# Transformer block: causal grouped-query attention between two gated feed-forward layers

A Trainium2 kernel in Tile, and a series of changes to it. Each change is traced through the code, then its result is given.

The kernel processes 2048 rows of 512 channels as 16 tiles of 128 rows: a first gated feed-forward layer, causal grouped-query attention over eight key groups, and a second gated feed-forward layer. The main loop walks 128 units of (half, group, batch, row tile), and `pre` and `part_a` of unit n + 1 are traced ahead of `part_b`, `extra` and `part_c` of unit n. TensorE multiplies float32r high and low parts into PSUM, VectorE and ScalarE take the results out, GpSimd does arithmetic in SBUF only, and the sync queue moves data. Rows of batches 2 and 3 wait in `x1_d`, and row tiles 0 to 7, called rows below, are parked in `base_d` and `z_d` until the final loop. Order comes from the traced dependences between reads and writes of tiles and from the slots of each tag, which are reused once every access to the earlier tile has ended.

## The inputs

The reference program's inputs, by name, type and shape:

~~~text
L0_attn_x: float32 [4, 512, 512]
L0_attn_Wq: float32 [512, 4096]
L0_attn_Wk: float32 [512, 1024]
L0_attn_Wv: float32 [512, 1024]
L0_attn_Wo: float32 [4096, 512]
L0_attn_bo: float32 [512]
L0_ffn_Wq: float32 [64, 512]
L0_ffn_Wr: float32 [48, 64]
L0_ffn_aux_keys: float32 [128, 64]
L0_ffn_aux_values: float32 [128, 512]
L0_ffn_Wvd: float32 [32, 512]
L0_ffn_Wvu: float32 [512, 32]
L0_ffn_Wu1: float32 [128, 512]
L0_ffn_bu1: float32 [128]
L0_ffn_Wu2: float32 [1, 128]
L0_ffn_bu2: float32 [1]
L0_ffn_gate_w1: float32 []
L0_ffn_gate_bias: float32 []
L0_ffn_log_rel: float32 [128]
~~~

## The kernel

This version passes the check below.

~~~python
import math
from contextlib import ExitStack
import numpy as np
import concourse.bass as bass
import concourse.tile as tile
from concourse import mybir
from concourse.masks import make_identity
from concourse._compat import with_exitstack
F32 = mybir.dt.float32
F32R = mybir.dt.float32r
AF = mybir.ActivationFunctionType
ALU = mybir.AluOpType
AX = mybir.AxisListType
P = 128
B, T, C = 4, 512, 512
H, G, D = 32, 8, 128
REP = H // G
NT = B * T // P
TPB = T // P
NCH = C // P
BOT, RDIM, NSLOT, VB = 64, 48, 128, 32
EPS = 1e-5
NEG = -3.0e38
BIG = 3.0e38
GELU_C = 2.0 * math.sqrt(2.0 / math.pi)
QK = D ** -0.5
@with_exitstack
def block_kernel(ctx: ExitStack, tc: tile.TileContext, a: dict, out: bass.AP):
    nc = tc.nc
    V, S, PL, PE, SY = nc.vector, nc.scalar, nc.gpsimd, nc.tensor, nc.sync
    cp = ctx.enter_context(tc.tile_pool(name="cp", bufs=1))
    sp = ctx.enter_context(tc.tile_pool(name="sp", bufs=2))
    pp = ctx.enter_context(tc.tile_pool(name="pp", bufs=2, space=bass.MemoryType.PSUM))
    dp = ctx.enter_context(tc.tile_pool(name="dp", bufs=1, space=bass.MemoryType.DRAM))
    S.preload_act_table_set("natural_log_exp_and_others")
    def ps(tag, bufs, name):
        return pp.tile([P, 512], F32, tag=tag, bufs=bufs, name=name)
    def ps_proj(name):
        return ps("pj", 2, name)
    def ps_t(name):
        return ps("pt", 2, name)
    def const(name, shape, src=None, dt=F32):
        t = cp.tile(shape, dt, tag=name, name=name)
        if src is not None:
            SY.dma_start(t, src)
        return t
    acc = {}
    def acc_tile(t):
        acc[t] = sp.tile([P, C], F32, tag="acc", bufs=10, name=f"acc{t}")
        return acc[t]
    x_ap = a["x"]
    def xrow(ap, t):
        return ap[t * P : (t + 1) * P, :]
    ident = const("ident", [P, P])
    make_identity(nc, ident)
    mv1 = const("mv1", [P, NT, 2])
    negm1 = const("negm1", [P, NT])
    r1 = const("r1", [P, NT])
    nv1 = const("nv1", [P, NT])
    ln1 = const("ln1", [P, NT])
    gt1 = const("gt1", [P, NT])
    mv3 = const("mv3", [P, NT, 2])
    r3 = const("r3", [P, NT])
    nv3 = const("nv3", [P, NT])
    ln3 = const("ln3", [P, NT])
    gt3 = const("gt3", [P, NT])
    def bn(x_tile, mv):
        st = sp.tile([P, 6], F32, tag="st6", bufs=3, name="st6")
        V.bn_stats(st, x_tile)
        V.bn_aggr(mv, st)
    def rstd(var, mean, r, negm, k):
        ve = sp.tile([P, k], F32, tag="ve", bufs=2, name="ve")
        y = sp.tile([P, k], F32, tag="yy", bufs=2, name="yy")
        w = sp.tile([P, k], F32, tag="yw", bufs=2, name="yw")
        V.tensor_scalar_add(ve, var, EPS)
        S.activation(y, ve, AF.Ln)
        S.activation(y, y, AF.Exp, scale=-0.5)
        V.tensor_mul(w, y, y)
        V.tensor_mul(w, w, ve)
        V.tensor_scalar(w, w, -0.5, 1.5, ALU.mult, ALU.add)
        V.tensor_mul(r, y, w)
        V.tensor_scalar_mul(negm, mean, -1.0)
    for t in range(NT):
        xt = acc_tile(t) if t < 2 * TPB else sp.tile([P, C], F32, tag="xl", bufs=2, name=f"xs{t}")
        SY.dma_start(xt, xrow(x_ap, t))
        bn(xt, mv1[:, t, :])
        if t % 4 == 3:
            s = slice(t - 3, t + 1)
            rstd(mv1[:, s, 1], mv1[:, s, 0], r1[:, s], negm1[:, s], 4)
    fw = const("fw", [P, NCH, 192], a["fw"])
    wr = const("wr", [RDIM, BOT], a["wr"])
    wrt = const("wrt", [BOT, RDIM], a["wrt"])
    kt = const("kt", [BOT, NSLOT], a["kt"])
    lr = const("lr", [P, NSLOT], a["lr"].partition_broadcast(P))
    bu1 = const("bu1", [P, P], a["bu1"].partition_broadcast(P))
    wu2 = const("wu2", [P, P], a["wu2"].partition_broadcast(P))
    nbu2 = const("nbu2", [P, 1], a["bu2"].partition_broadcast(P))
    ngw1 = const("ngw1", [P, 1], a["gw1"].partition_broadcast(P))
    ngb = const("ngb", [P, 1], a["gb"].partition_broadcast(P))
    bo = const("bo", [P, C], a["bo"].partition_broadcast(P))
    cos = const("cos", [P, T], a["cos"])
    sin = const("sin", [P, T], a["sin"])
    mask = const("mask", [P, T], a["mask"])
    for c_ in (nbu2, ngw1, ngb):
        V.tensor_scalar_mul(c_, c_, -1.0)
    ones = const("ones", [P, P])
    V.memset(ones, 1.0 / (B * T))
    gm = const("gm", [BOT, 2 * NSLOT])
    p0 = ps_t("p_rk")
    PE.matmul(p0[:RDIM, :NSLOT], wrt, kt, start=True, stop=True)
    rkt = sp.tile([P, NSLOT], F32, tag="fs0", bufs=2, name="rkt")
    V.tensor_copy(rkt[:RDIM], p0[:RDIM, :NSLOT])
    p1 = ps_t("p_g")
    PE.matmul(p1[:BOT, :NSLOT], wr, rkt[:RDIM], start=True, stop=True)
    V.tensor_scalar_mul(gm[:, :NSLOT], p1[:BOT, :NSLOT], 1.0 / math.sqrt(RDIM))
    V.tensor_scalar_mul(gm[:, NSLOT:], kt, 1.0 / math.sqrt(BOT))
    avt = sp.tile([P, NCH, P], F32, tag="wraw", bufs=2, name="avt")
    wvd = sp.tile([P, NCH, P], F32, tag="wraw", bufs=2, name="wvd")
    SY.dma_start(avt, a["avt"])
    SY.dma_start(wvd, a["wvd"])
    v2 = const("v2", [P, P])
    p2 = ps_t("p_v2")
    for c in range(NCH):
        PE.matmul(p2[:, :P], avt[:, c, :], wvd[:, c, :], start=(c == 0), stop=(c == NCH - 1))
    V.tensor_copy(v2, p2[:, :P])
    wvu = sp.tile([P, C], F32, tag="wraw", bufs=2, name="wvu")
    SY.dma_start(wvu, a["wvu"])
    ws = const("ws", [P, C], None, F32R)
    V.tensor_scalar_mul(wvu, wvu, 0.5)
    V.tensor_copy(ws, wvu)
    for q in (32, 96):
        V.tensor_sub(ws[q : q + 32], wvu[q : q + 32], ws[q : q + 32].bitcast(F32))
    zst = {}
    def ffn_front(t, xt, negm, r, lcol, zpersist):
        h = sp.tile([P, C], F32, tag="h", bufs=2, name=f"h{t}")
        PL.tensor_scalar(h, xt, negm, r, ALU.add, ALU.mult)
        pt = ps_t(f"pht{t}")
        for c in range(NCH):
            PE.transpose(pt[:, c * P : (c + 1) * P], h[:, c * P : (c + 1) * P], ident)
        ht = sp.tile([P, NCH, P], F32, tag="ht", bufs=1, name=f"ht{t}")
        S.copy(ht.rearrange("p c t -> p (c t)"), pt)
        V.scalar_tensor_tensor(xt, h, 0.5, xt, ALU.mult, ALU.add)
        pj = ps_proj(f"pfp{t}")
        for c in range(NCH):
            PE.matmul(pj[:, :192], ht[:, c, :], fw[:, c, :], start=(c == 0), stop=(c == NCH - 1))
        q = sp.tile([P, BOT], F32, tag="fq", bufs=1, name=f"fq{t}")
        S.copy(q, pj[:, :BOT])
        xg = sp.tile([P, P], F32, tag="xg", bufs=2, name=f"xg{t}")
        V.tensor_add(xg, pj[:, BOT:192], bu1)
        pq = ps_t(f"pq{t}")
        PE.transpose(pq[:BOT, :P], q, ident)
        qt = sp.tile([BOT, P], F32, tag="fqt", bufs=1, name=f"fqt{t}")
        S.copy(qt, pq[:BOT, :P])
        pr = ps_t(f"pr{t}")
        PE.matmul(pr[:, : 2 * NSLOT], qt, gm, start=True, stop=True)
        ra = sp.tile([P, 2, NSLOT], F32, tag="ra", bufs=2, name=f"ra{t}")
        V.tensor_add(
            ra,
            pr[:, : 2 * NSLOT].rearrange("p (a n) -> p a n", a=2),
            lr.unsqueeze(1).broadcast_to([P, 2, NSLOT]),
        )
        m8 = sp.tile([P, 8], F32, tag="m8", bufs=2, name=f"m8{t}")
        rp = sp.tile([P, NSLOT], F32, tag="fs0", bufs=2, name=f"rp{t}")
        V.max(m8, ra[:, 0, :])
        V.match_replace(rp, m8, ra[:, 0, :], NEG)
        V.tensor_tensor(rp, rp, ra[:, 0, :], ALU.is_equal)
        V.scalar_tensor_tensor(rp, rp, NEG, ra[:, 1, :], ALU.mult, ALU.add)
        mx = sp.tile([P, 1], F32, tag="mx", bufs=3, name=f"mx{t}")
        V.tensor_reduce(mx, rp, AX.X, ALU.max, negate=True)
        l = sp.tile([P, 1], F32, tag="fl", bufs=3, name=f"fl{t}")
        S.activation(rp, rp, AF.Exp, bias=mx, accum_out=l)
        V.reciprocal(l, l)
        V.tensor_scalar_mul(rp, rp, l)
        pw = ps_t(f"pw{t}")
        PE.transpose(pw[:, :P], rp, ident)
        wt = sp.tile([P, P], F32, tag="wt", bufs=1, name=f"wt{t}")
        S.copy(wt, pw[:, :P])
        pz = ps_t(f"pz{t}")
        PE.matmul(pz[:, :P], v2, wt, start=True, stop=True)
        if zpersist and t >= 2 * TPB:
            z = cp.tile([P, P], F32R, tag=f"z{t}", name=f"z{t}")
        else:
            z = sp.tile([P, P], F32R, tag="zt", bufs=4, name=f"zt{t}")
        S.copy(z, pz[:, :P])
        V.tensor_sub(z[64:128], pz[64:128, :P], z[64:128].bitcast(F32))
        zst[t] = z
        if zpersist and t < 2 * TPB:
            SY.dma_start(xrow(z_d, t), z.bitcast(F32))
        g1 = sp.tile([P, P], F32, tag="g1", bufs=2, name=f"g1{t}")
        S.activation(g1, xg, AF.Square)
        PL.tensor_scalar(g1, g1, 0.044715, 1.0, ALU.mult, ALU.add)
        PL.tensor_mul(g1, g1, xg)
        PL.tensor_scalar(g1, g1, BIG, -54.0, ALU.min, ALU.max)
        S.activation(g1, g1, AF.Exp, scale=-GELU_C)
        PL.tensor_mul(xg, xg, wu2)
        V.tensor_scalar_add(g1, g1, 1.0)
        V.reciprocal(g1, g1)
        g2 = sp.tile([P, P], F32, tag="g2", bufs=1, name=f"g2{t}")
        V.tensor_tensor_reduce(
            out=g2, in0=g1, in1=xg, scale=1.0, scalar=0.0, op0=ALU.mult, op1=ALU.add, accum_out=lcol
        )
    def logvar(var, r, nv):
        vh = sp.tile([P, NT], F32, tag="lv0", bufs=1, name="vh")
        w = sp.tile([P, NT], F32, tag="lv1", bufs=1, name="lvw")
        d = sp.tile([P, NT], F32, tag="lv2", bufs=1, name="lvd")
        e = sp.tile([P, NT], F32, tag="lv3", bufs=1, name="lve")
        V.tensor_mul(vh, r, r)
        V.tensor_mul(vh, vh, var)
        V.tensor_scalar_add(w, vh, 1.0)
        V.tensor_scalar_add(d, w, -1.0)
        S.activation(w, w, AF.Ln)
        V.tensor_scalar(e, d, 0.0, None, ALU.is_equal)
        V.tensor_scalar_max(d, d, 1e-30)
        V.reciprocal(d, d)
        V.tensor_mul(d, d, w)
        V.tensor_add(d, d, e)
        V.tensor_mul(d, d, vh)
        s = sp.tile([P, 1], F32, tag="lvs", bufs=1, name="lvs")
        V.tensor_reduce(s, d, AX.X, ALU.add)
        pm = ps_t("pmean")
        PE.matmul(pm[:, :1], ones, s, start=True, stop=True)
        V.tensor_scalar_add(s, pm[:, :1], 1e-6)
        V.reciprocal(s, s)
        V.tensor_scalar(nv, d, s, 0.5, ALU.mult, ALU.mult)
    def gate(lcols, nv, g, k):
        e = sp.tile([P, k], F32, tag="ge", bufs=2, name="ge")
        V.tensor_scalar(e, lcols, nbu2, -80.0, ALU.subtract, ALU.max)
        S.activation(e, e, AF.Exp, scale=-1.0)
        V.tensor_scalar_add(e, e, 1.0)
        V.reciprocal(e, e)
        V.scalar_tensor_tensor(e, e, 2.5, nv, ALU.mult, ALU.add)
        V.tensor_scalar(e, e, 0.0, 5.0, ALU.max, ALU.min)
        V.tensor_scalar(e, e, -0.5, 1.0 / 1.5, ALU.add, ALU.mult)
        V.tensor_scalar(e, e, 0.0, 1.0, ALU.max, ALU.min)
        V.tensor_scalar(e, e, ngw1, ngb, ALU.mult, ALU.add)
        V.tensor_scalar_min(e, e, 80.0)
        S.activation(e, e, AF.Exp)
        V.tensor_scalar_add(e, e, 1.0)
        V.reciprocal(e, e)
        V.scalar_tensor_tensor(g, e, 0.05, e, ALU.is_ge, ALU.mult)
    def ffn_back(t, xt, gcol):
        po = ps_t(f"pfo{t}")
        PE.matmul(po, zst[t], ws, start=True, stop=True)
        V.scalar_tensor_tensor(xt, po, gcol, xt, ALU.mult, ALU.add)
    xh, xl = {}, {}
    def ln2(t):
        xt = acc[t]
        mv = sp.tile([P, 2], F32, tag="mv2", bufs=2, name=f"mv2{t}")
        bn(xt, mv)
        rr = sp.tile([P, 2], F32, tag="rr2", bufs=2, name=f"rr2{t}")
        rstd(mv[:, 1:2], mv[:, 0:1], rr[:, 0:1], rr[:, 1:2], 1)
        h = sp.tile([P, C], F32, tag="h", bufs=2, name=f"xn{t}")
        PL.tensor_scalar(h, xt, rr[:, 1:2], rr[:, 0:1], ALU.add, ALU.mult)
        PL.tensor_add(xt, xt, bo)
        k = t // 2
        if t % 2 == 0:
            xh[k] = sp.tile([P, NCH, 256], F32R, tag="xh", bufs=4, name=f"xh{k}")
            xl[k] = sp.tile([P, NCH, 256], F32R, tag="xl_", bufs=4, name=f"xl{k}")
        pt = ps_t(f"pxt{t}")
        for c in range(NCH):
            PE.transpose(pt[:, c * P : (c + 1) * P], h[:, c * P : (c + 1) * P], ident)
        pv = pt.rearrange("p (c t) -> p c t", c=NCH)
        o = (t % 2) * P
        S.copy(xh[k][:, :, o : o + P], pv)
        V.tensor_sub(xl[k][:, :, o : o + P], pv, xh[k][:, :, o : o + P].bitcast(F32))
    def split_w(src, tag, bufs, name):
        raw = sp.tile([P, 512], F32, tag="wraw", bufs=2, name=f"raw_{name}")
        SY.dma_start(raw, src)
        w = sp.tile([P, 2, 512], F32R, tag=tag, bufs=bufs, name=name)
        S.copy(w[:, 0, :], raw)
        PL.tensor_sub(w[:, 1, :], raw, w[:, 0, :].bitcast(F32))
        return w
    W = {}
    def load_w(key):
        hf, kind, g, r = key
        nm = f"w{kind}{hf}_{g}_{r}"
        if kind == "k":
            W[key] = split_w(a["wk"][g], "wkv", 2, nm)
        elif kind == "v":
            W[key] = split_w(a["wv"][g], "wkv", 2, nm)
        elif kind == "q":
            W[key] = split_w(a["wq"][g * REP + r], "wq", 4, nm)
        else:
            W[key] = split_w(a["wo"][g * REP + r], "wo", 5, nm)
    def proj(dst, w, k):
        for c in range(NCH):
            wh = w[:, 0, c * P : (c + 1) * P]
            wl = w[:, 1, c * P : (c + 1) * P]
            PE.matmul(dst, wh, xh[k][:, c, :], start=(c == 0), stop=False)
            PE.matmul(dst, wh, xl[k][:, c, :], start=False, stop=False)
            PE.matmul(dst, wl, xh[k][:, c, :], start=False, stop=(c == NCH - 1))
    def rope(pq, ct, st, shape, hi, lo, name):
        t1 = sp.tile([P, 512], F32, tag="rt1", bufs=1, name=f"t1{name}")
        rr = sp.tile([P, 512], F32, tag="rt2", bufs=3, name=f"rr{name}")
        def v(x, o=0, n=P):
            x = x[o : o + n]
            return x.rearrange("p (u t) -> p u t", u=shape) if shape > 1 else x
        def tb(x, o=0, n=P):
            x = x[o : o + n]
            return x.unsqueeze(1).broadcast_to([n, shape, 512 // shape]) if shape > 1 else x
        V.tensor_mul(v(t1), v(pq), tb(ct))
        V.tensor_mul(v(rr, 0, 64), v(pq, 64, 64), tb(st, 64, 64))
        V.tensor_mul(v(rr, 64, 64), v(pq, 0, 64), tb(st, 0, 64))
        PL.tensor_add(rr, rr, t1)
        S.copy(hi, rr)
        PL.tensor_sub(lo, rr, hi.bitcast(F32))
        return rr
    KV = {}
    QQ = {}
    def kv_proj(hf, g, b):
        nm = f"{hf}_{g}_{b}"
        pk = ps_proj(f"pk{nm}")
        for p in range(2):
            proj(pk[:, p * 256 : (p + 1) * 256], W[(hf, "k", g, 0)], b * 2 + p)
        kk = sp.tile([P, 2, 512], F32R, tag="kk", bufs=2, name=f"kk{nm}")
        kr = rope(pk, cos, sin, 1, kk[:, 0, :], kk[:, 1, :], f"k{nm}")
        pv = ps_proj(f"pv{nm}")
        for p in range(2):
            proj(pv[:, p * 256 : (p + 1) * 256], W[(hf, "v", g, 0)], b * 2 + p)
        vt = sp.tile([P, 512], F32, tag="vt", bufs=1, name=f"vt{nm}")
        S.copy(vt, pv)
        pt = ps_t(f"pvt{nm}")
        for j in range(TPB):
            PE.transpose(pt[:, j * P : (j + 1) * P], vt[:, j * P : (j + 1) * P], ident)
        vv = sp.tile([P, 2, 512], F32R, tag="vv", bufs=2, name=f"vv{nm}")
        S.copy(vv[:, 0, :], pt)
        V.tensor_sub(vv[:, 1, :], pt, vv[:, 0, :].bitcast(F32))
        KV[(g, b)] = (kk, vv, kr)
    def q_proj(hf, g, b, p):
        nm = f"{hf}_{g}_{b}_{p}"
        qs = []
        for u in range(2):
            pq = ps_proj(f"pq{nm}_{u}")
            for w in range(2):
                proj(pq[:, w * 256 : (w + 1) * 256], W[(hf, "q", g, 2 * u + w)], b * 2 + p)
            qq = sp.tile([P, 2, 512], F32R, tag="qq", bufs=3, name=f"qq{nm}_{u}")
            rr = rope(
                pq,
                cos[:, p * 256 : (p + 1) * 256],
                sin[:, p * 256 : (p + 1) * 256],
                2,
                qq[:, 0, :],
                qq[:, 1, :],
                f"q{nm}_{u}",
            )
            qs.append((qq, rr))
        QQ[(g, b, p)] = qs
    PP = {}
    def part_a(hf, g, b, i):
        kk, vv, kr = KV[(g, b)]
        n = (i + 1) * P
        pr = []
        for r in range(REP):
            qq, rr = QQ[(g, b, i // 2)][r // 2]
            o = (r % 2) * 256 + (i % 2) * P
            s = ps("psc", 2, f"s{hf}{g}{b}{i}{r}")
            if i == 0:
                PE.matmul(s[:, :n], rr[:, o : o + P], kr[:, :n], start=True, stop=True)
            else:
                PE.matmul(s[:, :n], qq[:, 0, o : o + P], kk[:, 0, :n], start=True, stop=False)
                PE.matmul(s[:, :n], qq[:, 0, o : o + P], kk[:, 1, :n], start=False, stop=False)
                PE.matmul(s[:, :n], qq[:, 1, o : o + P], kk[:, 0, :n], start=False, stop=True)
            pb = sp.tile([P, 512], F32, tag="pb", bufs=5, name=f"pb{hf}{g}{b}{i}{r}")
            mx = sp.tile([P, 2], F32, tag="amx", bufs=6, name=f"mx{hf}{g}{b}{i}{r}")
            V.tensor_tensor_reduce(
                out=pb[:, :n],
                in0=s[:, :n],
                in1=mask[:, T - n :],
                scale=-QK,
                scalar=BIG,
                op0=ALU.add,
                op1=ALU.min,
                accum_out=mx[:, 0:1],
            )
            S.activation(
                pb[:, :n], pb[:, :n], AF.Exp, scale=-1.0, bias=mx[:, 0:1], accum_out=mx[:, 1:2]
            )
            V.reciprocal(mx[:, 1:2], mx[:, 1:2])
            PL.tensor_scalar(pb[:, :n], pb[:, :n], mx[:, 1:2], 1.0, ALU.mult, ALU.mult)
            pr.append(pb)
        PP[(g, b, i)] = pr
    def part_b(hf, g, b, i):
        kk, vv, kr = KV[(g, b)]
        pr = PP.pop((g, b, i))
        nm = f"{hf}{g}{b}{i}"
        po = ps("po", 1, f"po{nm}")
        for j in range(i + 1):
            pt = ps_t(f"ppt{nm}{j}")
            for r in range(REP):
                PE.transpose(pt[:, r * P : (r + 1) * P], pr[r][:, j * P : (j + 1) * P], ident)
            tt = sp.tile([P, 2, 512], F32R, tag="tt", bufs=3, name=f"tt{nm}{j}")
            S.copy(tt[:, 0, :], pt)
            V.tensor_sub(tt[:, 1, :], pt, tt[:, 0, :].bitcast(F32))
            vh = vv[:, 0, j * P : (j + 1) * P]
            vl = vv[:, 1, j * P : (j + 1) * P]
            PE.matmul(po, vh, tt[:, 0, :], start=(j == 0), stop=False)
            PE.matmul(po, vl, tt[:, 0, :], start=False, stop=False)
            PE.matmul(po, vh, tt[:, 1, :], start=False, stop=(j == i))
        ot = sp.tile([P, 2, 512], F32R, tag="ot", bufs=1, name=f"ot{nm}")
        S.copy(ot[:, 0, :], po)
        V.tensor_sub(ot[:, 1, :], po, ot[:, 0, :].bitcast(F32))
        return ot
    def part_c(hf, g, b, i, ot):
        py = ps("py", 1, f"py{hf}{g}{b}{i}")
        for r in range(REP):
            w = W[(hf, "o", g, r)]
            oh = ot[:, 0, r * P : (r + 1) * P]
            ol = ot[:, 1, r * P : (r + 1) * P]
            PE.matmul(py, oh, w[:, 0, :], start=(r == 0), stop=False)
            PE.matmul(py, oh, w[:, 1, :], start=False, stop=False)
            PE.matmul(py, ol, w[:, 0, :], start=False, stop=(r == REP - 1))
        xt = acc[b * TPB + i]
        V.tensor_add(xt, py, xt)
    x1_d = dp.tile([B * T, C], F32, tag="x1d", name="x1d")
    z_d = dp.tile([2 * TPB * P, P], F32, tag="zd", name="z_d")
    base_d = dp.tile([B * T, C], F32, tag="based", name="based")
    logvar(mv1[:, :, 1], r1, nv1)
    def ffn1_acc(b):
        for t in range(b * TPB, (b + 1) * TPB):
            ffn_front(t, acc[t], negm1[:, t : t + 1], r1[:, t : t + 1], ln1[:, t : t + 1], False)
        s = slice(b * TPB, (b + 1) * TPB)
        gate(ln1[:, s], nv1[:, s], gt1[:, s], TPB)
        for t in range(b * TPB, (b + 1) * TPB):
            ffn_back(t, acc[t], gt1[:, t : t + 1])
    def ffn1_spill(k):
        ts_ = []
        for t in (2 * k, 2 * k + 1):
            xt = sp.tile([P, C], F32, tag="xl", bufs=2, name=f"xf{t}")
            SY.dma_start(xt, xrow(x_ap, t))
            ffn_front(t, xt, negm1[:, t : t + 1], r1[:, t : t + 1], ln1[:, t : t + 1], False)
            ts_.append((t, xt))
        s = slice(2 * k, 2 * k + 2)
        gate(ln1[:, s], nv1[:, s], gt1[:, s], 2)
        for t, xt in ts_:
            ffn_back(t, xt, gt1[:, t : t + 1])
            SY.dma_start(xrow(x1_d, t), xt)
    def load_x1(t):
        xt = acc_tile(t)
        SY.dma_start(xt, xrow(x1_d, t))
        ln2(t)
    def ffn3(t, spill):
        xt = acc[t]
        bn(xt, mv3[:, t, :])
        nm = sp.tile([P, 1], F32, tag="nm3", bufs=2, name=f"nm3{t}")
        rstd(mv3[:, t, 1:2], mv3[:, t, 0:1], r3[:, t : t + 1], nm, 1)
        ffn_front(t, xt, nm, r3[:, t : t + 1], ln3[:, t : t + 1], True)
        if spill:
            SY.dma_start(xrow(base_d, t), xt)
    units = []
    for hf in range(2):
        for g in range(G):
            for b in (2 * hf, 2 * hf + 1):
                for i in range(TPB):
                    units.append((hf, g, b, i))
    def wkeys(hf, g):
        ks = [(hf, "k", g, 0), (hf, "v", g, 0)]
        ks += [(hf, "q", g, r) for r in range(REP)]
        ks += [(hf, "o", g, r) for r in range(REP)]
        return ks
    groups = [(hf, g) for hf in range(2) for g in range(G)]
    wq_list = []
    for hg in groups:
        wq_list += wkeys(*hg)
    wpos = [0]
    def load_until(n):
        while wpos[0] < min(n, len(wq_list)):
            load_w(wq_list[wpos[0]])
            wpos[0] += 1
    ffn1_acc(0)
    for t in range(TPB):
        ln2(t)
    load_until(10)
    def pre(n):
        hf, g, b, i = units[n]
        if i == 0:
            kv_proj(hf, g, b)
        if i % 2 == 0:
            q_proj(hf, g, b, i // 2)
    def extra(n):
        hf, g, b, i = units[n]
        if hf == 0:
            if g == 0 and b == 0 and i == 1:
                ffn1_acc(1)
                for t in range(TPB, 2 * TPB):
                    ln2(t)
            if 1 <= g <= 4 and b == 0 and i == 1:
                ffn1_spill(2 * TPB // 2 + g - 1)
            if g == 7 and b == 1:
                ffn3(i, True)
                for t in ((8, 9), (10,), (11,), ())[i]:
                    load_x1(t)
        else:
            if g == 0 and b == 2:
                ffn3(TPB + i, True)
                for t in ((12, 13), (14,), (15,), ())[i]:
                    load_x1(t)
            if g == 7 and b == 3:
                ffn3(2 * TPB + i, False)
    pre(0)
    part_a(*units[0])
    for n in range(len(units)):
        if n + 1 < len(units):
            pre(n + 1)
            part_a(*units[n + 1])
        gi, within = divmod(n, 8)
        load_until(10 * gi + 10 + (10 * within) // 7)
        ot = part_b(*units[n])
        extra(n)
        part_c(*units[n], ot)
    for t in range(3 * TPB, NT):
        ffn3(t, False)
    logvar(mv3[:, :, 1], r3, nv3)
    gate(ln3, nv3, gt3, NT)
    for t in range(2 * TPB):
        acc_tile(t)
    for t in list(range(2 * TPB, NT)) + list(range(2 * TPB)):
        xt = acc[t]
        if t < 2 * TPB:
            SY.dma_start(xt, xrow(base_d, t))
            z = sp.tile([P, P], F32R, tag="zt", bufs=4, name=f"zr{t}")
            zr = sp.tile([P, P], F32, tag="wt", bufs=1, name=f"zf{t}")
            SY.dma_start(zr, xrow(z_d, t))
            V.tensor_copy(z, zr)
            zst[t] = z
        ffn_back(t, xt, gt3[:, t : t + 1])
        SY.dma_start(xrow(out, t), xt)
def _tables():
    f = (np.float32(1.0) / np.power(
        np.float64(10000.0), (np.arange(0, D, 2, dtype=np.float32) / np.float32(D)).astype(np.float64)
    ).astype(np.float32)).astype(np.float32)
    ang = (np.arange(T, dtype=np.float32)[None, :] * f[:, None]).astype(np.float32).astype(np.float64)
    c, s = np.cos(ang).astype(np.float32), np.sin(ang).astype(np.float32)
    mask = np.zeros((P, T), np.float32)
    mask[:, T - P :] = np.where(np.arange(P)[None, :] <= np.arange(P)[:, None], 0.0, NEG)
    return np.concatenate([c, c]), np.concatenate([s, -s]), mask
def kernel(**inputs):
    import concourse.bacc as bacc
    from concourse.bass_utils import run_bass_kernel_spmd
    i = {k: np.asarray(v) for k, v in inputs.items()}
    perm = np.concatenate([np.arange(0, D, 2), np.arange(1, D, 2)])
    def heads(w, n, order):
        return w.reshape(NCH, P, n, D)[..., order].transpose(2, 1, 0, 3).reshape(n, P, NCH * D)
    def chunks(wt):
        return wt.reshape(NCH, P, wt.shape[1]).transpose(1, 0, 2)
    cos, sin, mask = _tables()
    fw = np.concatenate([chunks(i["L0_ffn_Wq"].T), chunks(i["L0_ffn_Wu1"].T)], axis=2)
    arrays = {
        "x": i["L0_attn_x"].reshape(B * T, C),
        "wq": heads(i["L0_attn_Wq"], H, perm),
        "wk": heads(i["L0_attn_Wk"], G, perm),
        "wv": heads(i["L0_attn_Wv"], G, np.arange(D)),
        "wo": i["L0_attn_Wo"].reshape(H, P, C),
        "bo": i["L0_attn_bo"].reshape(C),
        "fw": fw,
        "wr": i["L0_ffn_Wr"],
        "wrt": i["L0_ffn_Wr"].T,
        "kt": i["L0_ffn_aux_keys"].T,
        "avt": chunks(i["L0_ffn_aux_values"].T),
        "wvd": np.tile(chunks(i["L0_ffn_Wvd"].T), (1, 1, 4)),
        "wvu": np.tile(i["L0_ffn_Wvu"].T, (4, 1)),
        "bu1": i["L0_ffn_bu1"].reshape(P),
        "wu2": i["L0_ffn_Wu2"].reshape(P),
        "bu2": i["L0_ffn_bu2"].reshape(1),
        "gw1": i["L0_ffn_gate_w1"].reshape(1),
        "gb": i["L0_ffn_gate_bias"].reshape(1),
        "lr": i["L0_ffn_log_rel"].reshape(NSLOT),
        "cos": cos,
        "sin": sin,
        "mask": mask,
    }
    nc = bacc.Bacc("TRN2", target_bir_lowering=False, num_devices=1)
    feed, aps = {}, {}
    for name, arr in arrays.items():
        arr = np.ascontiguousarray(arr)
        feed[f"in_{name}_dram"] = arr
        aps[name] = nc.dram_tensor(
            f"in_{name}_dram", arr.shape, mybir.dt.from_np(arr.dtype), kind="ExternalInput"
        ).ap()
    out = nc.dram_tensor("out_0_dram", (B * T, C), F32, kind="ExternalOutput").ap()
    with tile.TileContext(nc) as tc:
        block_kernel(tc, aps, out)
    r = run_bass_kernel_spmd(nc, [feed], core_ids=[0])
    return r.results[0]["out_0_dram"].reshape(B, T, C)
~~~

## The check

Each version is built for the chip and then run in the instruction-level simulator with its race detector on. The run must end, and the outputs must be finite and agree with the reference within bounds. A version can fail by a data race (a PSUM bank conflict among them), a semaphore race, a deadlock, NaN or inf, wrong values, a read of memory that it has not written, or a refusal by the build. The simulator fills memory that was never written with NaN and refuses most reads of bytes that still belong to an earlier tile. Tile gives a tile its slot at its first write; tiles of one tag take their slots in the order in which the code first writes them, while other ready work may be reordered; a deadlock over slots is found when the kernel is built.

## Change 1, to the kernel above

~~~diff
--- before.py
+++ after.py
@@ -232,10 +232,8 @@
         V.tensor_scalar(e, e, 0.0, 5.0, ALU.max, ALU.min)
         V.tensor_scalar(e, e, -0.5, 1.0 / 1.5, ALU.add, ALU.mult)
         V.tensor_scalar(e, e, 0.0, 1.0, ALU.max, ALU.min)
-        V.tensor_scalar(e, e, ngw1, ngb, ALU.mult, ALU.add)
-        V.tensor_scalar_min(e, e, 80.0)
-        S.activation(e, e, AF.Exp)
-        V.tensor_scalar_add(e, e, 1.0)
+        S.activation(e, e, AF.Exp, scale=ngw1, bias=ngb)
+        V.tensor_scalar(e, e, BIG, 1.0, ALU.min, ALU.add)
         V.reciprocal(e, e)
         V.scalar_tensor_tensor(g, e, 0.05, e, ALU.is_ge, ALU.mult)
     def ffn_back(t, xt, gcol):
~~~

The change makes `gate` pass `ngw1` and `ngb` as the scale and bias of the second `Exp`, and replaces the clamp at 80.0 before it with a `min` against `BIG` after it. Two things are to be checked: whether the activation forms the same argument from the negated `ngw1` and `ngb`, and whether `e` is finite and correctly thresholded for every value that `Exp` can return.

`ngw1` and `ngb` are [P, 1] tiles filled by `partition_broadcast` and multiplied once by -1.0 in the loop over `(nbu2, ngw1, ngb)`. The removed line formed `e * ngw1 + ngb` with `ALU.mult, ALU.add`. The Trainium skill, page "ScalarE: Activation LUTs", states that an activation computes func(scale * in + bias) and takes scale and bias as per-partition pointer operands. The argument of `Exp` is therefore the same up to rounding.

Ahead of it, `V.tensor_scalar(e, e, 0.0, 1.0, ALU.max, ALU.min)` keeps `e` between 0 and 1, so finite weights give `Exp` no NaN, and it returns a value from 0 to infinity. For 0 the next line gives 1.0 and the reciprocal is 1.0. For infinity, `min` gives 3.0e38, adding 1.0 leaves 3.0e38 in fp32, and the reciprocal is about 3.3e-39 or zero. Both are below 0.05, so `ALU.is_ge` yields 0 and `g` is 0. The clamp at 80.0 produced about exp(-80) there, which the threshold also turned into 0. Every `e` that reaches the threshold is finite and falls on the right side of 0.05.

Verdict: it passes the check.

Result: the version passed the check.

## Change 2, to the kernel above

~~~diff
--- before.py
+++ after.py
@@ -281,7 +281,7 @@
         elif kind == "q":
             W[key] = split_w(a["wq"][g * REP + r], "wq", 4, nm)
         else:
-            W[key] = split_w(a["wo"][g * REP + r], "wo", 5, nm)
+            W[key] = split_w(a["wo"][g * REP + r], "wo", 4, nm)
     def proj(dst, w, k):
         for c in range(NCH):
             wh = w[:, 0, c * P : (c + 1) * P]
@@ -290,8 +290,8 @@
             PE.matmul(dst, wh, xl[k][:, c, :], start=False, stop=False)
             PE.matmul(dst, wl, xh[k][:, c, :], start=False, stop=(c == NCH - 1))
     def rope(pq, ct, st, shape, hi, lo, name):
-        t1 = sp.tile([P, 512], F32, tag="rt1", bufs=1, name=f"t1{name}")
-        rr = sp.tile([P, 512], F32, tag="rt2", bufs=3, name=f"rr{name}")
+        t1 = sp.tile([P, 512], F32, tag="rt", bufs=5, name=f"t1{name}")
+        rr = sp.tile([P, 512], F32, tag="rt", bufs=5, name=f"rr{name}")
         def v(x, o=0, n=P):
             x = x[o : o + n]
             return x.rearrange("p (u t) -> p u t", u=shape) if shape > 1 else x
~~~

The change cuts the "wo" tag from five slots to four and moves `t1` and `rr` of `rope` into one tag "rt" with five slots. Two things are to be checked: whether each next-group "wo" tile can get a slot without blocking the `part_c` reads that free it, and whether five "rt" slots cover every `rr` still needed by `part_a` together with the current `t1`.

`load_until` raises the next group's loaded count to 1, 2, 4, 5, 7, 8, 10 at `within` 1 to 7, so its first "wo" tile is written at 5. All four slots then hold the current group's tiles, which `part_c` reads through unit 7. The new copy waits for that read, with its raw data in "wraw". Units 5 to 7 use only the current "wo" tiles. `pre` of the next group's first unit stands ahead of `part_b` of unit 7 and needs k, v and four q weights. These precede the o weights in `wkeys`, hence in "wraw", and wait only for the projections of units 4 and 6. So `part_c` of unit 7 runs and frees the slots.

A batch's first `pre` writes six "rt" tiles: `t1`, `rr` for k, then twice for q. Each `t1` ends at `PL.tensor_add(rr, rr, t1)`, so at most three `rr` and one `t1` need be live, four of five slots. The three `rr` end in `part_a` with `i == 0`, placed before the next `rope` call at `i == 2`. "wo" shrinks by 4 KiB and "rt" adds 2, so the pool still fits.

Verdict: it passes the check.

Result: the version passed the check.

## Change 3, on top of change 2

~~~diff
--- before.py
+++ after.py
@@ -46,7 +46,7 @@
         return t
     acc = {}
     def acc_tile(t):
-        acc[t] = sp.tile([P, C], F32, tag="acc", bufs=10, name=f"acc{t}")
+        acc[t] = sp.tile([P, C], F32, tag="acc", bufs=9, name=f"acc{t}")
         return acc[t]
     x_ap = a["x"]
     def xrow(ap, t):
@@ -81,7 +81,7 @@
         V.tensor_mul(r, y, w)
         V.tensor_scalar_mul(negm, mean, -1.0)
     for t in range(NT):
-        xt = acc_tile(t) if t < 2 * TPB else sp.tile([P, C], F32, tag="xl", bufs=2, name=f"xs{t}")
+        xt = acc_tile(t) if t < 2 * TPB else sp.tile([P, C], F32, tag="h", bufs=3, name=f"xs{t}")
         SY.dma_start(xt, xrow(x_ap, t))
         bn(xt, mv1[:, t, :])
         if t % 4 == 3:
@@ -132,7 +132,7 @@
         V.tensor_sub(ws[q : q + 32], wvu[q : q + 32], ws[q : q + 32].bitcast(F32))
     zst = {}
     def ffn_front(t, xt, negm, r, lcol, zpersist):
-        h = sp.tile([P, C], F32, tag="h", bufs=2, name=f"h{t}")
+        h = sp.tile([P, C], F32, tag="h", bufs=3, name=f"h{t}")
         PL.tensor_scalar(h, xt, negm, r, ALU.add, ALU.mult)
         pt = ps_t(f"pht{t}")
         for c in range(NCH):
@@ -177,14 +177,14 @@
         S.copy(wt, pw[:, :P])
         pz = ps_t(f"pz{t}")
         PE.matmul(pz[:, :P], v2, wt, start=True, stop=True)
-        if zpersist and t >= 2 * TPB:
+        if zpersist and t >= 3 * TPB:
             z = cp.tile([P, P], F32R, tag=f"z{t}", name=f"z{t}")
         else:
             z = sp.tile([P, P], F32R, tag="zt", bufs=4, name=f"zt{t}")
         S.copy(z, pz[:, :P])
         V.tensor_sub(z[64:128], pz[64:128, :P], z[64:128].bitcast(F32))
         zst[t] = z
-        if zpersist and t < 2 * TPB:
+        if zpersist and t < 3 * TPB:
             SY.dma_start(xrow(z_d, t), z.bitcast(F32))
         g1 = sp.tile([P, P], F32, tag="g1", bufs=2, name=f"g1{t}")
         S.activation(g1, xg, AF.Square)
@@ -249,7 +249,7 @@
         bn(xt, mv)
         rr = sp.tile([P, 2], F32, tag="rr2", bufs=2, name=f"rr2{t}")
         rstd(mv[:, 1:2], mv[:, 0:1], rr[:, 0:1], rr[:, 1:2], 1)
-        h = sp.tile([P, C], F32, tag="h", bufs=2, name=f"xn{t}")
+        h = sp.tile([P, C], F32, tag="h", bufs=3, name=f"xn{t}")
         PL.tensor_scalar(h, xt, rr[:, 1:2], rr[:, 0:1], ALU.add, ALU.mult)
         PL.tensor_add(xt, xt, bo)
         k = t // 2
@@ -317,7 +317,7 @@
         pv = ps_proj(f"pv{nm}")
         for p in range(2):
             proj(pv[:, p * 256 : (p + 1) * 256], W[(hf, "v", g, 0)], b * 2 + p)
-        vt = sp.tile([P, 512], F32, tag="vt", bufs=1, name=f"vt{nm}")
+        vt = sp.tile([P, 512], F32, tag="rt", bufs=5, name=f"vt{nm}")
         S.copy(vt, pv)
         pt = ps_t(f"pvt{nm}")
         for j in range(TPB):
@@ -333,7 +333,7 @@
             pq = ps_proj(f"pq{nm}_{u}")
             for w in range(2):
                 proj(pq[:, w * 256 : (w + 1) * 256], W[(hf, "q", g, 2 * u + w)], b * 2 + p)
-            qq = sp.tile([P, 2, 512], F32R, tag="qq", bufs=3, name=f"qq{nm}_{u}")
+            qq = sp.tile([P, 2, 512], F32R, tag="qq", bufs=4, name=f"qq{nm}_{u}")
             rr = rope(
                 pq,
                 cos[:, p * 256 : (p + 1) * 256],
@@ -360,7 +360,7 @@
                 PE.matmul(s[:, :n], qq[:, 0, o : o + P], kk[:, 0, :n], start=True, stop=False)
                 PE.matmul(s[:, :n], qq[:, 0, o : o + P], kk[:, 1, :n], start=False, stop=False)
                 PE.matmul(s[:, :n], qq[:, 1, o : o + P], kk[:, 0, :n], start=False, stop=True)
-            pb = sp.tile([P, 512], F32, tag="pb", bufs=5, name=f"pb{hf}{g}{b}{i}{r}")
+            pb = sp.tile([P, 512], F32, tag="pb", bufs=8, name=f"pb{hf}{g}{b}{i}{r}")
             mx = sp.tile([P, 2], F32, tag="amx", bufs=6, name=f"mx{hf}{g}{b}{i}{r}")
             V.tensor_tensor_reduce(
                 out=pb[:, :n],
@@ -412,7 +412,7 @@
         xt = acc[b * TPB + i]
         V.tensor_add(xt, py, xt)
     x1_d = dp.tile([B * T, C], F32, tag="x1d", name="x1d")
-    z_d = dp.tile([2 * TPB * P, P], F32, tag="zd", name="z_d")
+    z_d = dp.tile([3 * TPB * P, P], F32, tag="zd", name="z_d")
     base_d = dp.tile([B * T, C], F32, tag="based", name="based")
     logvar(mv1[:, :, 1], r1, nv1)
     def ffn1_acc(b):
@@ -425,7 +425,7 @@
     def ffn1_spill(k):
         ts_ = []
         for t in (2 * k, 2 * k + 1):
-            xt = sp.tile([P, C], F32, tag="xl", bufs=2, name=f"xf{t}")
+            xt = sp.tile([P, C], F32, tag="h", bufs=3, name=f"xf{t}")
             SY.dma_start(xt, xrow(x_ap, t))
             ffn_front(t, xt, negm1[:, t : t + 1], r1[:, t : t + 1], ln1[:, t : t + 1], False)
             ts_.append((t, xt))
@@ -485,35 +485,36 @@
                     ln2(t)
             if 1 <= g <= 4 and b == 0 and i == 1:
                 ffn1_spill(2 * TPB // 2 + g - 1)
-            if g == 7 and b == 1:
-                ffn3(i, True)
-                for t in ((8, 9), (10,), (11,), ())[i]:
-                    load_x1(t)
-        else:
-            if g == 0 and b == 2:
-                ffn3(TPB + i, True)
-                for t in ((12, 13), (14,), (15,), ())[i]:
-                    load_x1(t)
-            if g == 7 and b == 3:
-                ffn3(2 * TPB + i, False)
+        if n >= 7 * 8:
+            m = n - 57 if hf == 0 or g == 0 else n - 121
+            if 0 <= m < 8:
+                t = m + (0 if n < 80 else 2 * TPB)
+                ffn3(t, t < 2 * TPB)
+                if n < 80:
+                    for u in ((), (), (8,), (9, 10), (11,), (), (12,), (13, 14))[m]:
+                        load_x1(u)
+            elif n == 65:
+                load_x1(15)
     pre(0)
     part_a(*units[0])
     for n in range(len(units)):
+        if n == 0:
+            pre(1)
+        if n + 2 < len(units):
+            pre(n + 2)
         if n + 1 < len(units):
-            pre(n + 1)
             part_a(*units[n + 1])
         gi, within = divmod(n, 8)
         load_until(10 * gi + 10 + (10 * within) // 7)
         ot = part_b(*units[n])
         extra(n)
         part_c(*units[n], ot)
-    for t in range(3 * TPB, NT):
-        ffn3(t, False)
+    ffn3(NT - 1, False)
     logvar(mv3[:, :, 1], r3, nv3)
     gate(ln3, nv3, gt3, NT)
-    for t in range(2 * TPB):
-        acc_tile(t)
     for t in list(range(2 * TPB, NT)) + list(range(2 * TPB)):
+        if t < 2 * TPB:
+            acc_tile(t)
         xt = acc[t]
         if t < 2 * TPB:
             SY.dma_start(xt, xrow(base_d, t))
~~~

The change resizes and merges several `sp` tags, runs `pre` two units ahead, reschedules `ffn3` and `load_x1`, and puts `zst[8]` to `zst[11]` in "zt". Two things are to be checked: whether every `load_x1` fills its `acc`, `xh` and `xl` tiles before the earlier `pre` reads them, and whether the four "zt" slots keep those `zst` tiles intact until the final `ffn_back`.

`load_x1` runs at n = 59 for row 8, 60 for 9 and 10, 61 for 11, 63 for 12, 64 for 13 and 14, and 65 for 15. `pre(64)`, which reads `xh[4]` and `xh[5]`, stands at n = 62; `pre(68)`, which reads `xh[6]` and `xh[7]`, stands at n = 66. Every read follows its writes. `xh[0]` to `xh[3]` are last read at n = 54, 56, 58 and 60 and replaced at 59, 60, 63 and 64. In "acc", row 8 takes the ninth slot, and rows 9 to 15 take those of rows 0 to 6, stored to `base_d` at n = 57 to 63.

`ffn3(8)` to `ffn3(11)` run at n = 121 to 124 and take the four "zt" slots, since rows 0 to 7 ended with their `z_d` store. Rows 12 to 15 use `cp`. The next "zt" write is row 0's reload, which the final loop places after `ffn_back` of rows 8 to 15.

In `ffn1_spill` two `xt` and one `h` are live, which fills the three "h" slots. With `vt` still at most four "rt" tiles need be live, since `part_a` with `i == 0` stands before the next `rope` call. `pre` of a new group at `within` 6 needs six weights, and seven are loaded at 5. `sp` grows by a net 4 KiB to about 186.1, and `cp`, without z8 to z11, leaves about 187.2.

Verdict: it passes the check.

Result: the version passed the check.

## Change 4, to the kernel above

~~~diff
--- before.py
+++ after.py
@@ -317,7 +317,7 @@
         pv = ps_proj(f"pv{nm}")
         for p in range(2):
             proj(pv[:, p * 256 : (p + 1) * 256], W[(hf, "v", g, 0)], b * 2 + p)
-        vt = sp.tile([P, 512], F32, tag="vt", bufs=1, name=f"vt{nm}")
+        vt = sp.tile([P, 512], F32, tag="rt", bufs=5, name=f"vt{nm}")
         S.copy(vt, pv)
         pt = ps_t(f"pvt{nm}")
         for j in range(TPB):
@@ -333,7 +333,7 @@
             pq = ps_proj(f"pq{nm}_{u}")
             for w in range(2):
                 proj(pq[:, w * 256 : (w + 1) * 256], W[(hf, "q", g, 2 * u + w)], b * 2 + p)
-            qq = sp.tile([P, 2, 512], F32R, tag="qq", bufs=3, name=f"qq{nm}_{u}")
+            qq = sp.tile([P, 2, 512], F32R, tag="qq", bufs=4, name=f"qq{nm}_{u}")
             rr = rope(
                 pq,
                 cos[:, p * 256 : (p + 1) * 256],
~~~

The change gives `vt` the tag "rt" with five slots in place of "vt" with one, and raises "qq" from three slots to four. Two things are to be checked: whether all pools together still fit an SBUF partition with these slot counts, and whether every `vt` and `qq` slot is released by its transposes and `part_a` reads before it is written again.

In `sp` the slots per partition come, in KiB, to 20 for "acc", 32 for "xh" and "xl_", 44 for "wkv", "wq" and "wo", 16 for "kk" and "vv", 12 for "qq", 16 for "tt" and "ot", 10 for "pb", 8 for "rt1" and "rt2", 2 for "vt", 12 for "wraw", "xl" and "h", 2 for "ht" and about 10.1 for the small tags: about 184.1. `rope` still uses "rt1" and "rt2", so the new tag "rt" serves `vt` alone. Its five tiles of 2 KiB replace one, adding 8 KiB, and a fourth `qq` adds 4. `sp` now asks for about 196.1 KiB.

The Trainium skill, page "SBUF — State Buffer", gives about 208 KiB usable per partition. `cp` takes about 22.8 of it, of which z8 to z15 are 4, so about 185.2 remain. The pool is some 11 KiB too large and the build cannot place it.

The release of the slots is sound: the four transposes that end a `vt` and the `part_a` reads that end a `qq` depend on no later write of the same tag.

Verdict: the build refuses it.

Result: the version was refused by the build.

~~~text
ValueError: Not enough space for pool "sp" with 196.0625 kb per partition, max_allocated=0 in MemoryType.SB. There was 185 kb per partition left
  Pool allocated at kernel.py:32
  line 581, in kernel: block_kernel(tc, aps, out)
~~~

## Change 5, on top of change 1

~~~diff
--- before.py
+++ after.py
@@ -185,15 +185,14 @@
         V.tensor_sub(z[64:128], pz[64:128, :P], z[64:128].bitcast(F32))
         zst[t] = z
         if zpersist and t < 2 * TPB:
-            SY.dma_start(xrow(z_d, t), z.bitcast(F32))
+            SY.dma_start(xrow(z_d, t), z)
         g1 = sp.tile([P, P], F32, tag="g1", bufs=2, name=f"g1{t}")
         S.activation(g1, xg, AF.Square)
         PL.tensor_scalar(g1, g1, 0.044715, 1.0, ALU.mult, ALU.add)
         PL.tensor_mul(g1, g1, xg)
-        PL.tensor_scalar(g1, g1, BIG, -54.0, ALU.min, ALU.max)
         S.activation(g1, g1, AF.Exp, scale=-GELU_C)
         PL.tensor_mul(xg, xg, wu2)
-        V.tensor_scalar_add(g1, g1, 1.0)
+        V.tensor_scalar(g1, g1, BIG, 1.0, ALU.min, ALU.add)
         V.reciprocal(g1, g1)
         g2 = sp.tile([P, P], F32, tag="g2", bufs=1, name=f"g2{t}")
         V.tensor_tensor_reduce(
@@ -224,9 +223,8 @@
         V.tensor_scalar(nv, d, s, 0.5, ALU.mult, ALU.mult)
     def gate(lcols, nv, g, k):
         e = sp.tile([P, k], F32, tag="ge", bufs=2, name="ge")
-        V.tensor_scalar(e, lcols, nbu2, -80.0, ALU.subtract, ALU.max)
-        S.activation(e, e, AF.Exp, scale=-1.0)
-        V.tensor_scalar_add(e, e, 1.0)
+        S.activation(e, lcols, AF.Exp, scale=-1.0, bias=nbu2)
+        V.tensor_scalar(e, e, BIG, 1.0, ALU.min, ALU.add)
         V.reciprocal(e, e)
         V.scalar_tensor_tensor(e, e, 2.5, nv, ALU.mult, ALU.add)
         V.tensor_scalar(e, e, 0.0, 5.0, ALU.max, ALU.min)
@@ -358,7 +356,7 @@
                 PE.matmul(s[:, :n], qq[:, 0, o : o + P], kk[:, 0, :n], start=True, stop=False)
                 PE.matmul(s[:, :n], qq[:, 0, o : o + P], kk[:, 1, :n], start=False, stop=False)
                 PE.matmul(s[:, :n], qq[:, 1, o : o + P], kk[:, 0, :n], start=False, stop=True)
-            pb = sp.tile([P, 512], F32, tag="pb", bufs=5, name=f"pb{hf}{g}{b}{i}{r}")
+            pb = sp.tile([P, 512], F32, tag="pb", bufs=6, name=f"pb{hf}{g}{b}{i}{r}")
             mx = sp.tile([P, 2], F32, tag="amx", bufs=6, name=f"mx{hf}{g}{b}{i}{r}")
             V.tensor_tensor_reduce(
                 out=pb[:, :n],
@@ -410,7 +408,7 @@
         xt = acc[b * TPB + i]
         V.tensor_add(xt, py, xt)
     x1_d = dp.tile([B * T, C], F32, tag="x1d", name="x1d")
-    z_d = dp.tile([2 * TPB * P, P], F32, tag="zd", name="z_d")
+    z_d = dp.tile([2 * TPB * P, P], F32R, tag="zd", name="z_d")
     base_d = dp.tile([B * T, C], F32, tag="based", name="based")
     logvar(mv1[:, :, 1], r1, nv1)
     def ffn1_acc(b):
@@ -490,8 +488,7 @@
         else:
             if g == 0 and b == 2:
                 ffn3(TPB + i, True)
-                for t in ((12, 13), (14,), (15,), ())[i]:
-                    load_x1(t)
+                load_x1(12 + i)
             if g == 7 and b == 3:
                 ffn3(2 * TPB + i, False)
     pre(0)
@@ -516,9 +513,7 @@
         if t < 2 * TPB:
             SY.dma_start(xt, xrow(base_d, t))
             z = sp.tile([P, P], F32R, tag="zt", bufs=4, name=f"zr{t}")
-            zr = sp.tile([P, P], F32, tag="wt", bufs=1, name=f"zf{t}")
-            SY.dma_start(zr, xrow(z_d, t))
-            V.tensor_copy(z, zr)
+            SY.dma_start(z, xrow(z_d, t))
             zst[t] = z
         ffn_back(t, xt, gt3[:, t : t + 1])
         SY.dma_start(xrow(out, t), xt)
~~~

The change moves the remaining `Exp` clamps behind the activation, keeps `z_d` in F32R, gives "pb" six slots and loads one `x1_d` tile per unit with `load_x1(12 + i)`. Two things are to be checked: whether `xh[7]` and `xl[7]` are completely written before `kv_proj` for batch 3 reads them, and whether `g1` and `e` are finite for every `Exp` result.

`load_x1(12 + i)` runs in `extra(n)` for n = 64 to 67, so row 15 fills the second half of `xh[7]` and `xl[7]` in `extra(67)`. In that iteration `pre(68)` stands earlier, and its `kv_proj` reads all 256 columns, 128 of them unwritten. This is a fault.

`Exp` returns 0 to infinity here, and `min` with `BIG` plus 1.0 gives 1.0 to 3.0e38, so the reciprocals in `g1` and `e` are finite.

The build stops before n = 67. At n = 60, `extra` calls `ffn3(0, True)`, and `ffn_front` reaches `SY.dma_start(xrow(z_d, t), z)` with `z` and `z_d` both F32R. The Trainium skill, page "DMA: Bandwidth & Descriptors", states that a float32r source is read as float32, so a float32r destination always casts, and that only GpSimd may issue a casting DMA. `SY` is `nc.sync`, so this call is refused. The sixth "pb" slot also lifts `sp` to about 186.1 KiB where about 185.2 remain, but that sum is complete only when the whole body has been traced.

Verdict: the build refuses it.

Result: the version was refused by the build.

~~~text
ValueError: only gpsimd can initiate dmas that cast (dtypes that differ, or float32r to float32r), but attempted to cast in_=AP(tensor=Tile(name='zt0_10374', shape=VecI64([128, 128]), dtype=dt.float32r, base_partition=0, manual_sbuf_range=None, manual_base_name=None, donated_from=None), offset=0, ap=[[128, 128], [1, 128]], const_val=None, runtime_checks=(), dep_tracking_offset=None) to out=AP(tensor=Tile(name='z_d_268', shape=VecI64([1024, 128]), dtype=dt.float32r, base_partition=0, manual_sbuf_range=None, manual_base_name=None, donated_from=None), offset=0, ap=[[128, 128], [1, 128]], const_val=None, runtime_checks=(), dep_tracking_offset=None)
  line 503, in block_kernel: extra(n)
  line 485, in extra: ffn3(i, True)
  line 442, in ffn3: ffn_front(t, xt, nm, r3[:, t : t + 1], ln3[:, t : t + 1], True)
[cut]
~~~

## Change 6, on top of change 3

~~~diff
--- before.py
+++ after.py
@@ -518,6 +518,7 @@
         xt = acc[t]
         if t < 2 * TPB:
             SY.dma_start(xt, xrow(base_d, t))
+        if t < 3 * TPB:
             z = sp.tile([P, P], F32R, tag="zt", bufs=4, name=f"zr{t}")
             zr = sp.tile([P, P], F32, tag="wt", bufs=1, name=f"zf{t}")
             SY.dma_start(zr, xrow(z_d, t))
@@ -578,7 +579,7 @@
             f"in_{name}_dram", arr.shape, mybir.dt.from_np(arr.dtype), kind="ExternalInput"
         ).ap()
     out = nc.dram_tensor("out_0_dram", (B * T, C), F32, kind="ExternalOutput").ap()
-    with tile.TileContext(nc) as tc:
+    with tile.TileContext(nc, schedule_with_timeline_sim=True) as tc:
         block_kernel(tc, aps, out)
     r = run_bass_kernel_spmd(nc, [feed], core_ids=[0])
     return r.results[0]["out_0_dram"].reshape(B, T, C)
~~~

The change reloads `zst[8]` to `zst[11]` from `z_d` in the final loop and builds the kernel with `schedule_with_timeline_sim=True`. Two things are to be checked: whether rows 8 to 11 of `z_d` are written by `ffn_front` before the reload reads them, and whether the order chosen under that scheduling option lets every tile of each shared tag obtain its slot.

`extra` at n = 121 to 124 calls `ffn3` for rows 8 to 11, and `ffn_front` stores `z.bitcast(F32)` under `t < 3 * TPB`. `z_d` has `3 * TPB * P` = 1536 rows, so rows 1024 to 1535 lie inside. The reload stands in the final loop, after the stores, and depends on them through the same tile. The store is now the last access to each first `z`, so the four "zt" slots come free for the reloads. The stored bits already are F32R values, which the copy keeps.

The weight tags have writes that stand in the code before the reads that free their slots. The next group's k is written at `within` 1 and waits for `kv_proj` of unit 4 at 2; its first q at 3 waits for `q_proj` of unit 6 at 4; its first o at 5 waits for `part_c` of unit 7. Those readers use current weights. `pre` of the next group, ahead of that `part_c`, needs only k, v and q, which precede o in `wkeys` and "wraw". In the other tags each write stands after the last access to the tile whose slot it takes, so no circle of waits closes, whichever ready instruction the scheduler takes.

Verdict: it passes the check.

Result: the version passed the check.

## Change 7, on top of change 2

~~~diff
--- before.py
+++ after.py
@@ -46,7 +46,7 @@
         return t
     acc = {}
     def acc_tile(t):
-        acc[t] = sp.tile([P, C], F32, tag="acc", bufs=10, name=f"acc{t}")
+        acc[t] = sp.tile([P, C], F32, tag="acc", bufs=9, name=f"acc{t}")
         return acc[t]
     x_ap = a["x"]
     def xrow(ap, t):
@@ -81,7 +81,7 @@
         V.tensor_mul(r, y, w)
         V.tensor_scalar_mul(negm, mean, -1.0)
     for t in range(NT):
-        xt = acc_tile(t) if t < 2 * TPB else sp.tile([P, C], F32, tag="xl", bufs=2, name=f"xs{t}")
+        xt = acc_tile(t) if t < 2 * TPB else sp.tile([P, C], F32, tag="h", bufs=3, name=f"xs{t}")
         SY.dma_start(xt, xrow(x_ap, t))
         bn(xt, mv1[:, t, :])
         if t % 4 == 3:
@@ -317,7 +317,7 @@
         pv = ps_proj(f"pv{nm}")
         for p in range(2):
             proj(pv[:, p * 256 : (p + 1) * 256], W[(hf, "v", g, 0)], b * 2 + p)
-        vt = sp.tile([P, 512], F32, tag="vt", bufs=1, name=f"vt{nm}")
+        vt = sp.tile([P, 512], F32, tag="rt", bufs=5, name=f"vt{nm}")
         S.copy(vt, pv)
         pt = ps_t(f"pvt{nm}")
         for j in range(TPB):
@@ -333,7 +333,7 @@
             pq = ps_proj(f"pq{nm}_{u}")
             for w in range(2):
                 proj(pq[:, w * 256 : (w + 1) * 256], W[(hf, "q", g, 2 * u + w)], b * 2 + p)
-            qq = sp.tile([P, 2, 512], F32R, tag="qq", bufs=3, name=f"qq{nm}_{u}")
+            qq = sp.tile([P, 2, 512], F32R, tag="qq", bufs=4, name=f"qq{nm}_{u}")
             rr = rope(
                 pq,
                 cos[:, p * 256 : (p + 1) * 256],
@@ -360,7 +360,7 @@
                 PE.matmul(s[:, :n], qq[:, 0, o : o + P], kk[:, 0, :n], start=True, stop=False)
                 PE.matmul(s[:, :n], qq[:, 0, o : o + P], kk[:, 1, :n], start=False, stop=False)
                 PE.matmul(s[:, :n], qq[:, 1, o : o + P], kk[:, 0, :n], start=False, stop=True)
-            pb = sp.tile([P, 512], F32, tag="pb", bufs=5, name=f"pb{hf}{g}{b}{i}{r}")
+            pb = sp.tile([P, 512], F32, tag="pb", bufs=8, name=f"pb{hf}{g}{b}{i}{r}")
             mx = sp.tile([P, 2], F32, tag="amx", bufs=6, name=f"mx{hf}{g}{b}{i}{r}")
             V.tensor_tensor_reduce(
                 out=pb[:, :n],
@@ -412,7 +412,7 @@
         xt = acc[b * TPB + i]
         V.tensor_add(xt, py, xt)
     x1_d = dp.tile([B * T, C], F32, tag="x1d", name="x1d")
-    z_d = dp.tile([2 * TPB * P, P], F32, tag="zd", name="z_d")
+    z_d = dp.tile([3 * TPB * P, P], F32, tag="zd", name="z_d")
     base_d = dp.tile([B * T, C], F32, tag="based", name="based")
     logvar(mv1[:, :, 1], r1, nv1)
     def ffn1_acc(b):
~~~

The change gives "acc" nine slots, loads the `xs` tiles under "h" with three, moves `vt` into "rt", enlarges "qq" and "pb", and lengthens `z_d`. Two things are to be checked: whether the "h" requests of the first loop, `ffn_front` and `ln2` agree on a slot count that the build accepts, and whether nine "acc" slots suffice at each `load_x1` and final reload.

In the first loop, t = 8 is the first row beyond `2 * TPB`, and it asks `sp` for `tag="h", bufs=3`. Rows 8 to 15 thereby fix the tag at three slots. `ffn1_acc(0)` comes later and calls `ffn_front` for row 0, which still asks for `tag="h", bufs=2`; `ln2` holds the same 2. One tag has one set of slots, so the build refuses the line in `ffn_front`, the first request that disagrees.

Nine "acc" slots would suffice. At n = 60, row 8 takes the ninth, and rows 9 to 15 take the slots of rows 0 to 6, each stored to `base_d` by an `ffn3` that stands earlier. In the final loop, row 0 takes row 7's slot.

There is a second fault. "qq" adds 4 KiB and "pb" 6, while "acc" and `vt` save 2 each, so even with two "h" slots `sp` rises from about 182.1 to 188.1 KiB. About 185.2 of 208 remain beside `cp`. That sum needs every tag of the body, and tracing stops at row 0.

Verdict: the build refuses it.

Result: the version was refused by the build.

~~~text
AssertionError: In a pool, same tags must have the same bufs, align_bytes and offset, but bufs 2 != 3 or align_bytes 32 != 32 or offset None != None for h
  line 581, in kernel: block_kernel(tc, aps, out)
  line 469, in block_kernel: ffn1_acc(0)
  line 420, in ffn1_acc: ffn_front(t, acc[t], negm1[:, t : t + 1], r1[:, t : t + 1], ln1[:, t : t + 1], False)
  line 135, in ffn_front: h = sp.tile([P, C], F32, tag="h", bufs=2, name=f"h{t}")
~~~

## Change 8, to the kernel above

~~~diff
--- before.py
+++ after.py
@@ -137,7 +137,7 @@
         pt = ps_t(f"pht{t}")
         for c in range(NCH):
             PE.transpose(pt[:, c * P : (c + 1) * P], h[:, c * P : (c + 1) * P], ident)
-        ht = sp.tile([P, NCH, P], F32, tag="ht", bufs=1, name=f"ht{t}")
+        ht = sp.tile([P, NCH, P], F32, tag="ht", bufs=2, name=f"ht{t}")
         S.copy(ht.rearrange("p c t -> p (c t)"), pt)
         V.scalar_tensor_tensor(xt, h, 0.5, xt, ALU.mult, ALU.add)
         pj = ps_proj(f"pfp{t}")
@@ -177,7 +177,7 @@
         S.copy(wt, pw[:, :P])
         pz = ps_t(f"pz{t}")
         PE.matmul(pz[:, :P], v2, wt, start=True, stop=True)
-        if zpersist and t >= 2 * TPB:
+        if zpersist:
             z = cp.tile([P, P], F32R, tag=f"z{t}", name=f"z{t}")
         else:
             z = sp.tile([P, P], F32R, tag="zt", bufs=4, name=f"zt{t}")
~~~

The change gives "ht" two slots and places every `z` made with `zpersist` in `cp` under its own tag. Two things are to be checked: whether `cp` and `sp` together still fit an SBUF partition with the added `z` tiles and `ht` slot, and whether the `z_d` rows stored from the `cp` tiles are the ones that the final loop reloads through "zt".

With `if zpersist:`, `ffn3` creates z0 to z7 in `cp` beside z8 to z15. Each is 128 fp32 values, 512 bytes per partition, so `cp` grows by 4 KiB from about 22.8 to 26.8. Of the roughly 208 KiB usable in a partition, about 181.2 remain for `sp`.

`sp` holds, in KiB, 20 for "acc", 32 for "xh" and "xl_", 44 for the weight tags, 16 for "kk" and "vv", 12 for "qq", 16 for "tt" and "ot", 10 for "pb", 8 for "rt1" and "rt2", 2 for "vt", 12 for "wraw", "xl" and "h", and about 10.1 for small tags. "zt" stays at four slots within these, because the first feed-forward layer and the reloads use it. With "ht" at 4 instead of 2, the sum is about 186.1 KiB, nearly 5 more than remain, so the pool cannot be placed.

The row numbers agree: `ffn_front` stores row t below `2 * TPB` to `xrow(z_d, t)`, and the final loop reads `xrow(z_d, t)` for the same t.

Verdict: the build refuses it.

Result: the version was refused by the build.

~~~text
ValueError: Not enough space for pool "sp" with 186.0625 kb per partition, max_allocated=0 in MemoryType.SB. There was 181 kb per partition left
  Pool allocated at kernel.py:32
  line 581, in kernel: block_kernel(tc, aps, out)
~~~

## Change 9, to the kernel above

~~~diff
--- before.py
+++ after.py
@@ -360,7 +360,7 @@
                 PE.matmul(s[:, :n], qq[:, 0, o : o + P], kk[:, 0, :n], start=True, stop=False)
                 PE.matmul(s[:, :n], qq[:, 0, o : o + P], kk[:, 1, :n], start=False, stop=False)
                 PE.matmul(s[:, :n], qq[:, 1, o : o + P], kk[:, 0, :n], start=False, stop=True)
-            pb = sp.tile([P, 512], F32, tag="pb", bufs=5, name=f"pb{hf}{g}{b}{i}{r}")
+            pb = sp.tile([P, 512], F32, tag="pb", bufs=8, name=f"pb{hf}{g}{b}{i}{r}")
             mx = sp.tile([P, 2], F32, tag="amx", bufs=6, name=f"mx{hf}{g}{b}{i}{r}")
             V.tensor_tensor_reduce(
                 out=pb[:, :n],
@@ -412,7 +412,7 @@
         xt = acc[b * TPB + i]
         V.tensor_add(xt, py, xt)
     x1_d = dp.tile([B * T, C], F32, tag="x1d", name="x1d")
-    z_d = dp.tile([2 * TPB * P, P], F32, tag="zd", name="z_d")
+    z_d = dp.tile([3 * TPB * P, P], F32, tag="zd", name="z_d")
     base_d = dp.tile([B * T, C], F32, tag="based", name="based")
     logvar(mv1[:, :, 1], r1, nv1)
     def ffn1_acc(b):
~~~

The change raises "pb" from five slots to eight and lengthens `z_d` from `2 * TPB * P` to `3 * TPB * P` rows. Two things are to be checked: whether all pools still fit an SBUF partition with eight `pb` tiles, and whether every row of `z_d` that the final loop reads has been written by `ffn_front`.

A `pb` tile is [P, 512] in F32, 2 KiB per partition, so eight slots take 16 KiB where five took 10. The other tags of `sp` hold, in KiB, 20 for "acc", 32 for "xh" and "xl_", 44 for "wkv", "wq" and "wo", 16 for "kk" and "vv", 12 for "qq", 16 for "tt" and "ot", 8 for "rt1" and "rt2", 2 for "vt", 12 for "wraw", "xl" and "h", 2 for "ht" and about 10.1 for small tags. Together with "pb" that is about 190.1 KiB. `cp` takes about 22.8 of the roughly 208 KiB usable in a partition, z8 to z15 included, which leaves about 185.2. The pool is about 5 KiB too large, and the build cannot place it.

The longer `z_d` lies in the DRAM pool `dp` and costs no SBUF. `ffn_front` stores to it only under `t < 2 * TPB`, and the final loop reads it only under the same condition. Rows 0 to 1023 are written and read, and the added 512 rows are touched by neither. The refusal comes from "pb" alone.

Verdict: the build refuses it.

Result: the version was refused by the build.

~~~text
ValueError: Not enough space for pool "sp" with 190.0625 kb per partition, max_allocated=0 in MemoryType.SB. There was 185 kb per partition left
  Pool allocated at kernel.py:32
  line 581, in kernel: block_kernel(tc, aps, out)
~~~
